# A change to a kernel

A Trainium2 kernel in Tile for eight cores. Each change is traced through the code before it is run; then its result is given, and at the end why.

## The inputs

From the reference program:

~~~python
kernel_name = 'mk_seq_preln_d1_jaxref_r8_ceedd5'
_drawn_inputs = setup_float32
def setup_float32(seed: int=0):
    np.random.seed(seed)
    _w = jnp.asarray
    def _L0_attn_setup():
        import jax, jax.numpy as jnp
        import numpy as np
        DIM = 128
        HEADS = 16
        HEAD_DIM = 64
        WINDOW = 64
        key = jax.random.key(0)
        ks = jax.random.split(key, 9)
        s = lambda fan_in: 1.0 / np.sqrt(fan_in)
        x = jax.random.normal(ks[0], (2, 256, DIM), dtype=jnp.float32)
        W1 = jax.random.uniform(ks[1], (DIM, DIM), jnp.float32, -s(DIM), s(DIM))
        b1 = jax.random.uniform(ks[2], (DIM,), jnp.float32, -s(DIM), s(DIM))
        W2 = jax.random.uniform(ks[3], (DIM, DIM), jnp.float32, -s(DIM), s(DIM))
        b2 = jax.random.uniform(ks[4], (DIM,), jnp.float32, -s(DIM), s(DIM))
        Wg = jax.random.uniform(ks[5], (3 * HEADS * HEAD_DIM, DIM), jnp.float32, -s(DIM), s(DIM))
        bg = jax.random.uniform(ks[6], (3 * HEADS * HEAD_DIM,), jnp.float32, -s(DIM), s(DIM))
        Wo = jax.random.uniform(ks[7], (DIM, HEADS * HEAD_DIM), jnp.float32, -s(HEADS * HEAD_DIM), s(HEADS * HEAD_DIM))
        bo = jax.random.uniform(ks[8], (DIM,), jnp.float32, -s(HEADS * HEAD_DIM), s(HEADS * HEAD_DIM))
        return {'x': x, 'W1': W1, 'b1': b1, 'W2': W2, 'b2': b2, 'Wg': Wg, 'bg': bg, 'Wo': Wo, 'bo': bo}
    _L0_attn_in = _L0_attn_setup()
    def _L0_ffn_setup():
        import jax, jax.numpy as jnp
        import numpy as np
        N_EMBD = 128
        N_STATE = 512
        key = jax.random.key(0)
        k_x, k_w1, k_b1, k_w2, k_b2 = jax.random.split(key, 5)
        x = jax.random.normal(k_x, (4, 256, N_EMBD), dtype=jnp.float32)
        w1 = jax.random.normal(k_w1, (N_EMBD, N_STATE), dtype=jnp.float32) * (1.0 / np.sqrt(N_EMBD))
        b1 = jax.random.normal(k_b1, (N_STATE,), dtype=jnp.float32) * 0.02
        w2 = jax.random.normal(k_w2, (N_STATE, N_EMBD), dtype=jnp.float32) * (1.0 / np.sqrt(N_STATE))
        b2 = jax.random.normal(k_b2, (N_EMBD,), dtype=jnp.float32) * 0.02
        return {'x': x, 'w1': w1, 'b1': b1, 'w2': w2, 'b2': b2}
    _L0_ffn_in = _L0_ffn_setup()
    _d = {'L0_attn_x': _L0_attn_in['x'], 'L0_attn_W1': _L0_attn_in['W1'], 'L0_attn_b1': _L0_attn_in['b1'], 'L0_attn_W2': _L0_attn_in['W2'], 'L0_attn_b2': _L0_attn_in['b2'], 'L0_attn_Wg': _L0_attn_in['Wg'], 'L0_attn_bg': _L0_attn_in['bg'], 'L0_attn_Wo': _L0_attn_in['Wo'], 'L0_attn_bo': _L0_attn_in['bo'], 'L0_ffn_w1': _L0_ffn_in['w1'], 'L0_ffn_b1': _L0_ffn_in['b1'], 'L0_ffn_w2': _L0_ffn_in['w2'], 'L0_ffn_b2': _L0_ffn_in['b2']}
    _x0 = _d['L0_attn_x']
    _d['L0_attn_x'] = jax.random.normal(jax.random.fold_in(jax.random.key(0), 1), (32, 256, 128), dtype=_x0.dtype)
    del _x0
    return _d
def setup_float32(seed=0):
    import zlib
    import numpy as np
    out = dict(_drawn_inputs(seed))
    spreads = {}
    factors = {'L0_attn_W1': 8.0,
     'L0_attn_b1': 8.0,
     'L0_attn_W2': 3.973,
     'L0_attn_b2': 2.733,
     'L0_attn_bo': 8.197,
     'L0_ffn_b1': 5.085,
     'L0_ffn_b2': 3.33}
    for name, (base, spread) in spreads.items():
        noise = np.random.default_rng([zlib.crc32(name.encode()), seed]).standard_normal(out[name].shape)
        drawn = base * np.exp(spread * noise) if base else spread * noise
        out[name] = jnp.asarray(drawn.astype(out[name].dtype))
    for name, factor in factors.items():
        out[name] = (out[name] * factor).astype(out[name].dtype)
    return out
def setup_inputs():
    return {k: jnp.asarray(v).astype(jnp.bfloat16) for k, v in setup_float32(0).items()}
~~~

## The kernel

This version passes the check below.

~~~python
import numpy as np
import ml_dtypes
from concourse import bass, mybir
from concourse.kernels.custom_comms.mesh import tile_mesh_allgather_device
F32 = mybir.dt.float32
BF = mybir.dt.bfloat16
AX = mybir.AxisListType
ALU = mybir.AluOpType
ACT = mybir.ActivationFunctionType
NB = 4
NH = 60
NEG = -1e30
GROUPS = [list(range(8))]
def input_shard_spec():
    return {"L0_attn_x": (("core_a", "core_b", "hbm"), None, None)}
def _const_tables():
    bf = ml_dtypes.bfloat16
    cq = np.zeros((128, 2, 128), np.float32)
    for i in range(192):
        r = i if i < 60 else i - 60 if i < 64 else i - 64 if i < 124 else i - 124 if i < 184 else i - 184
        cq[i % 128, i // 128, r] = 1.0
        cq[i % 128, i // 128, 64 + r] = 1.0
    aug = np.zeros((128, 6, 128), np.float32)
    j = np.arange(128)
    for g in range(2):
        for k, off in ((0, 64), (1, 124), (3, 0), (4, 60), (5, 120)):
            for r in range(NH):
                aug[64 * g + r, k, :] = np.where(j >= off + r, NEG, 0.0)
    msk = np.zeros((128, 3, 128), np.float32)
    for g in range(2):
        for r in range(64):
            msk[64 * g + r, 0, r] = 1.0
            msk[64 * g + r, 1, 64 + r] = 1.0
            msk[64 * g + r, 2, :64] = np.where(np.arange(64) >= r, NEG, 0.0)
            msk[64 * g + r, 2, 64:] = NEG
    sel = np.zeros((128, 4), np.float32)
    for g in range(2):
        for i in range(4):
            sel[64 * g + NH + i, i] = 1.0
    ident = np.eye(128, dtype=np.float32)
    return [np.ascontiguousarray(a.reshape(128, -1)).astype(bf) for a in (cq, aug, msk, ident, sel)]
def kernel(tc, ins, outs):
    nc = tc.nc
    out = outs[0]
    x = ins["L0_attn_x"]
    cq_np, aug_np, msk_np, id_np, sel_np = _const_tables()
    cq_d = nc.inline_tensor(cq_np, "c_cq")
    aug_d = nc.inline_tensor(aug_np, "c_aug")
    msk_d = nc.inline_tensor(msk_np, "c_msk")
    sel_d = nc.inline_tensor(sel_np, "c_sel")
    id_d = nc.inline_tensor(id_np, "c_id")
    with (
        tc.sbuf_pool(name="const", bufs=1) as cp,
        tc.sbuf_pool(name="work", bufs=2) as wp,
        tc.psum_pool(name="ss", bufs=2) as ssp,
        tc.psum_pool(name="mm", bufs=4) as mp,
    ):
        xs = cp.tile([128, 8, 128], BF, name="xs")
        ident = cp.tile([128, 128], BF, name="ident")
        w1n = cp.tile([128, 2, 128], BF, name="w1n")
        wgn = cp.tile([128, 3, 8, 128], BF, name="wgn")
        won = cp.tile([128, 1024], BF, name="won")
        f1 = cp.tile([128, 512], BF, name="f1")
        f2 = cp.tile([128, 4, 128], BF, name="f2")
        augb = cp.tile([128, 6, 128], BF, name="augb")
        aug = cp.tile([128, 4, 6, 128], BF, name="aug")
        sel = cp.tile([128, 4], BF, name="sel")
        self_ = cp.tile([128, 4], F32, name="self_")
        msk = cp.tile([128, 3, 128], BF, name="msk")
        cqs = [cp.tile([128, 2, 128], BF, name=f"cq{i}") for i in range(2)]
        b1 = cp.tile([128, 1], BF, name="b1")
        b2 = cp.tile([128, 1], BF, name="b2")
        bgn = cp.tile([24, 128], BF, name="bgn")
        bqs = cp.tile([128, 8], F32, name="bqs")
        bv = cp.tile([128, 8], BF, name="bv")
        fb1 = cp.tile([128, 4], BF, name="fb1")
        bo_b = cp.tile([128, 128], BF, name="bo_b")
        fb2_b = cp.tile([128, 128], BF, name="fb2_b")
        warm = cp.tile([128, 1], F32, name="warm")
        xsb = xs[:].rearrange("p (b n) d -> p b n d", n=2)
        xf = x[:, :, :].rearrange("b (p n) d -> p b n d", n=2)
        wgf = ins["L0_attn_Wg"][:, :].rearrange("(s p n) d -> p s n d", s=3, n=8)
        nc.sync.dma_start(out=xsb[:, 0], in_=xf[:, 0])
        nc.scalar.dma_start(out=ident[:], in_=id_d[:, :])
        nc.gpsimd.dma_start(out=b1[:], in_=ins["L0_attn_b1"][:].unsqueeze(1))
        nc.sync.dma_start(out=w1n[:, 0], in_=ins["L0_attn_W1"][:, :])
        nc.scalar.dma_start(out=w1n[:, 1], in_=ins["L0_attn_W2"][:, :])
        nc.sync.dma_start(out=wgn[:, 0], in_=wgf[:, 0])
        nc.scalar.dma_start(out=wgn[:, 1], in_=wgf[:, 1])
        nc.gpsimd.dma_start(out=b2[:], in_=ins["L0_attn_b2"][:].unsqueeze(1))
        nc.gpsimd.dma_start(out=bgn[:], in_=ins["L0_attn_bg"][:].rearrange("(n p) -> n p", p=128))
        nc.sync.dma_start(out=msk[:].rearrange("p a b -> p (a b)"), in_=msk_d[:, :])
        nc.sync.dma_start(out=wgn[:, 2], in_=wgf[:, 2])
        nc.sync.dma_start(out=cqs[0][:].rearrange("p a b -> p (a b)"), in_=cq_d[:, :])
        nc.sync.dma_start(out=sel[:], in_=sel_d[:, :])
        nc.sync.dma_start(out=augb[:].rearrange("p a b -> p (a b)"), in_=aug_d[:, :])
        nc.sync.dma_start(out=xsb[:, 1:4], in_=xf[:, 1:4])
        nc.sync.dma_start(out=won[:], in_=ins["L0_attn_Wo"][:, :])
        nc.gpsimd.dma_start(out=bo_b[:], in_=ins["L0_attn_bo"][:].partition_broadcast(128))
        nc.sync.dma_start(out=f1[:], in_=ins["L0_ffn_w1"][:, :])
        nc.sync.dma_start(out=f2[:], in_=ins["L0_ffn_w2"][:, :].rearrange("(p n) d -> p n d", n=4))
        nc.gpsimd.dma_start(out=fb1[:], in_=ins["L0_ffn_b1"][:].rearrange("(p n) -> p n", n=4))
        nc.gpsimd.dma_start(out=fb2_b[:], in_=ins["L0_ffn_b2"][:].partition_broadcast(128))
        nc.gpsimd.memset(warm[:], 0.0)
        nc.scalar.activation(warm[:], warm[:], ACT.Tanh)
        mhalf = cp.tile([128, 8], F32, name="mhalf")
        nc.gpsimd.memset(mhalf[:], -0.5)
        b1h = cp.tile([128, 1], F32, name="b1h")
        nc.gpsimd.tensor_scalar(b1h[:], b1[:], 0.5, None, op0=ALU.mult)
        bgp = cp.tile([24, 2, 8, 8], BF, name="bgp")
        nc.gpsimd.tensor_copy(bgp[:], bgn[:].rearrange("t (g c n) -> t g n c", g=2, n=8))
        wonp = cp.tile([128, 8, 2, 8, 8], BF, name="wonp")
        w12t = cp.tile([128, 2, 128], BF, name="w12t")
        wgt = cp.tile([128, 3, 16, 8, 8], BF, name="wgt")
        wot = cp.tile([128, 8, 128], BF, name="wot")
        ht = [cp.tile([128, 256], BF, name=f"ht{b}") for b in range(NB)]
        vbuf = [cp.tile([128, 2, 8, 65], BF, name=f"v{i}") for i in range(3)]
        pbuf = [cp.tile([128, 2, 512], BF, name=f"pb{i}") for i in range(4)]
        for v in vbuf:
            nc.gpsimd.memset(v[:, :, :, 64:65], 1.0)
        for p in pbuf:
            nc.gpsimd.memset(p[:, :, 0:64], 0.0)
        xb = cp.tile([128, 8, 128], F32, name="xb")
        outt = cp.tile([128, 8, 128], BF, name="outt")
        every = cp.tile([128, 8, 1024], BF, name="every")
        wq = lambda t: wgt[:, 0, 2 * t : 2 * t + 2].rearrange("p a b c -> p (a b c)")
        wk = lambda t: wgt[:, 1, 2 * t : 2 * t + 2].rearrange("p a b c -> p (a b c)")
        def copy(eng, dst, src):
            if eng is nc.scalar:
                nc.scalar.copy(dst, src)
            else:
                eng.tensor_copy(dst, src)
        def mtile(shape, dt, name):
            return mp.tile(shape, dt, name=name, tag="mm")
        def wg_section(s, eng):
            ps = mtile([128, 8, 128], BF, "wps")
            for n in range(8):
                nc.tensor.transpose(ps[:, n], wgn[:, s, n], ident[:])
            for hh, e in enumerate(eng):
                copy(e, wgt[:, s, 8 * hh : 8 * hh + 8], ps[:, :, 64 * hh : 64 * hh + 64].rearrange("p n (h c) -> p h n c", c=8))
        def rstd_of(mv, n, nm):
            r = wp.tile([128, n], F32, name=nm)
            nc.gpsimd.tensor_scalar(r[:], mv[:, :, 1], 1e-5, None, op0=ALU.add)
            nc.gpsimd.tensor_tensor(r[:], r[:], mhalf[:, 0:n], op=ALU.pow)
            return r
        def ln(src, nm, eng):
            st = wp.tile([128, 2, 6], F32, name="st" + nm)
            mv = wp.tile([128, 2, 2], F32, name="mv" + nm)
            for n in range(2):
                nc.vector.bn_stats(st[:, n], src[:, n])
                nc.vector.bn_aggr(mv[:, n], st[:, n])
            r = rstd_of(mv, 2, "rs" + nm)
            xn = wp.tile([128, 2, 128], BF, name="xn" + nm)
            for n in range(2):
                eng.tensor_scalar(xn[:, n], src[:, n], mv[:, n, 0:1], r[:, n : n + 1], op0=ALU.subtract, op1=ALU.mult)
            return xn
        def front(b):
            xn = ln(xs[:, 2 * b : 2 * b + 2], "1", nc.vector if b == 0 else nc.gpsimd)
            yield
            xt = wp.tile([128, 256], BF, name="xt")
            ps = mtile([128, 2, 128], BF, "tps")
            for n in range(2):
                nc.tensor.transpose(ps[:, n], xn[:, n], ident[:])
            nc.scalar.copy(xt[:].rearrange("d (p n) -> d n p", n=2), ps[:])
            yield
            z = mtile([128, 256], F32, "z")
            nc.tensor.matmul(z[:], lhsT=w12t[:, 0], rhs=xt[:], start=True, stop=True)
            th = wp.tile([128, 256], F32, name="th")
            zb = wp.tile([128, 256], F32, name="zb")
            nc.scalar.activation(th[:], z[:], ACT.Tanh, bias=b1h[:, 0:1], scale=0.5)
            if b == 0:
                nc.vector.tensor_scalar(zb[:], z[:], b1[:, 0:1], None, op0=ALU.add)
            else:
                nc.scalar.activation(zb[:], z[:], ACT.Identity, bias=b1[:, 0:1])
            uu = wp.tile([128, 256], BF, name="uu")
            if b == 0:
                nc.vector.scalar_tensor_tensor(uu[:], th[:], 1.0, zb[:], op0=ALU.add, op1=ALU.mult)
            else:
                nc.gpsimd.tensor_scalar(th[:], th[:], 1.0, None, op0=ALU.add)
                nc.gpsimd.tensor_tensor(uu[:], th[:], zb[:], op=ALU.mult)
            yield
            hp = mtile([128, 256], F32, "hp")
            nc.tensor.matmul(hp[:], lhsT=w12t[:, 1], rhs=uu[:], start=True, stop=True)
            nc.scalar.activation(ht[b][:], hp[:], ACT.Identity, bias=b2[:, 0:1], scale=0.5)
        qk = {}
        def proj(u, part):
            b, half = divmod(u, 2)
            if part == 0:
                qk[u] = (wp.tile([128, 4, 256], BF, name="qt", bufs=4), wp.tile([128, 4, 256], BF, name="kt", bufs=4))
            qt, kt = qk[u]
            kind, i = (("q", 0), ("k", 0), ("v", 0), ("q", 1), ("k", 1), ("v", 1))[part]
            if kind == "q":
                ps = mtile([128, 2, 256], F32, "qp")
                for n in range(2):
                    nc.tensor.matmul(ps[:, n], lhsT=wq(4 * half + 2 * i + n), rhs=ht[b][:], start=n == 0, stop=True, skip_group_check=True)
                for n in range(2):
                    t = 4 * half + 2 * i + n
                    nc.scalar.activation(qt[:, 2 * i + n], ps[:, n], ACT.Identity, bias=bqs[:, t : t + 1], scale=0.125)
            elif kind == "k":
                ps = mtile([128, 2, 256], F32, "kp")
                for n in range(2):
                    nc.tensor.matmul(ps[:, n], lhsT=wk(4 * half + 2 * i + n), rhs=ht[b][:], start=n == 0, stop=True, skip_group_check=True)
                nc.scalar.copy(kt[:, 2 * i : 2 * i + 2], ps[:])
            else:
                ps = mtile([128, 8, 64], F32, "vp")
                nc.tensor.matmul(
                    ps[:].rearrange("p a b -> p (a b)"),
                    lhsT=ht[b][:, 128 * i : 128 * i + 128],
                    rhs=wgt[:, 2, 8 * half : 8 * half + 8].rearrange("p a b c -> p (a b c)"),
                    start=True,
                    stop=True,
                )
                nc.scalar.copy(vbuf[u % 3][:, i, :, 0:64], ps[:])
        gs = [slice(64 * g, 64 * g + 64) for g in range(2)]
        def smax(k):
            u, i = divmod(k, 4)
            qt, kt = qk[u]
            s = ssp.tile([128, 2, 512], F32, name="s", tag="ss")
            mm = lambda g, o, l, r, st: nc.tensor.matmul(s[:, g, o], lhsT=l, rhs=r, start=st, stop=True, skip_group_check=True)
            for g in range(2):
                mm(g, slice(0, 192), qt[gs[g], i, 0:128], kt[gs[g], i, 0:192], True)
            for g in range(2):
                mm(g, slice(192, 448), qt[gs[g], i, 128:256], kt[gs[g], i, :], False)
            for g in range(2):
                mm(g, slice(64, 192), msk[gs[g], 0], msk[gs[g], 2], False)
            for g in range(2):
                mm(g, slice(384, 448), msk[gs[g], 0], msk[gs[g], 2, 0:64], False)
            for g in range(2):
                mm(g, slice(128, 192), msk[gs[g], 1], msk[gs[g], 2, 0:64], False)
            cq = cqs[u % 2]
            for qb, (lo, hi) in enumerate(((0, 192), (192, 448))):
                nc.vector.tensor_reduce(
                    cq[:, qb].rearrange("p (g c) -> p g c", g=2)[:, :, NH + i],
                    s[:, :, lo:hi],
                    axis=AX.X,
                    op=ALU.max,
                    negate=True,
                )
        zt = {}
        def zbuild(u):
            z = wp.tile([128, 256], BF, name="zt")
            ps = mtile([128, 2, 128], BF, "zps")
            for qb in range(2):
                nc.tensor.transpose(ps[:, qb], cqs[u % 2][:, qb], ident[:])
            nc.scalar.copy(z[:], ps[:].rearrange("p a b -> p (a b)"))
            zt[u] = z
        ACOLS = ((64, 124, 3, -64), (124, 184, 4, -64), (184, 256, 5, -64), (0, 60, 0, 192), (60, 64, 1, 192), (64, 256, 2, 192))
        def scoret(k):
            u, i = divmod(k, 4)
            qt, kt = qk[u]
            z = zt[u]
            s = ssp.tile([128, 2, 512], F32, name="st_", tag="ss")
            mm = lambda g, o, l, r, st: nc.tensor.matmul(s[:, g, o], lhsT=l, rhs=r, start=st, stop=True, skip_group_check=True)
            for g in range(2):
                mm(g, slice(0, 192), kt[gs[g], i, 128:256], qt[gs[g], i, 64:256], True)
            for g in range(2):
                mm(g, slice(192, 448), kt[gs[g], i, 0:128], qt[gs[g], i, :], False)
            for lo, hi, j, sh in ACOLS:
                for g in range(2):
                    mm(g, slice(lo + sh, hi + sh), aug[gs[g], i, j], z[gs[g], lo:hi], False)
            nc.scalar.activation(pbuf[k % 4][:, :, 64:512], s[:, :, 0:448], ACT.Exp)
        ot = {}
        ons = {}
        def pv(k):
            u, i = divmod(k, 4)
            p = pbuf[k % 4]
            o = mtile([128, 4, 65], F32, "o")
            v = vbuf[u % 3]
            for qb in range(2):
                for g in range(2):
                    c = 2 * qb + g
                    h = 2 * i + g
                    nc.tensor.matmul(o[:, c], lhsT=p[:, g, 256 + 128 * qb : 384 + 128 * qb], rhs=v[:, 0, h], start=c == 0, stop=False, skip_group_check=True)
                    nc.tensor.matmul(o[:, c], lhsT=p[:, g, 128 * qb : 128 * qb + 128], rhs=v[:, 1, h], start=False, stop=True, skip_group_check=True)
            rl = wp.tile([128, 4, 1], F32, name="rl")
            nc.vector.reciprocal(rl[:], o[:, :, 64:65])
            on = wp.tile([128, 4, 64], BF, name="on", bufs=3)
            nc.vector.tensor_tensor(on[:], o[:, :, 0:64], rl[:].broadcast_to([128, 4, 64]), op=ALU.mult)
            ons[k] = on
        def otr(k):
            u, i = divmod(k, 4)
            b, half = divmod(u, 2)
            on = ons.pop(k)
            if half == 0 and i == 0:
                ot[b] = wp.tile([128, 8, 256], BF, name="ot", bufs=3)
            ps = mtile([128, 2, 128], BF, "ops")
            for qb in range(2):
                nc.tensor.transpose(ps[:, qb], on[:, 2 * qb : 2 * qb + 2].rearrange("p a b -> p (a b)"), ident[:])
            nc.vector.tensor_copy(ot[b][:, 4 * half + i], ps[:].rearrange("p a b -> p (a b)"))
        mid = {}
        def tail_a(b, early=None):
            y = mtile([128, 2, 128], F32, "y")
            otb = ot[b][:].rearrange("c t (p n) -> c t n p", n=2)
            for t in range(8):
                for n in range(2):
                    nc.tensor.matmul(
                        y[:, n], lhsT=otb[:, t, n], rhs=wot[:, t],
                        start=n == 0 and t == 0, stop=t == 7, skip_group_check=True,
                    )
                if t == 6 and early is not None:
                    early()
            x2 = wp.tile([128, 2, 128], F32, name="x2")
            nc.vector.tensor_tensor(x2[:], y[:], xb[:, 2 * b : 2 * b + 2], op=ALU.add)
            yield
            xn = ln(x2, "2", nc.vector if b == NB - 1 else nc.gpsimd)
            yield
            xt = wp.tile([128, 256], BF, name="xt2", bufs=4)
            ps = mtile([128, 2, 128], BF, "tps2")
            for n in range(2):
                nc.tensor.transpose(ps[:, n], xn[:, n], ident[:])
            copy(nc.vector if b == NB - 1 else nc.scalar, xt[:], ps[:].rearrange("p a b -> p (a b)"))
            x3 = wp.tile([128, 2, 128], F32, name="x3", bufs=4)
            nc.gpsimd.tensor_tensor(x3[:], x2[:], fb2_b[:].unsqueeze(1).broadcast_to([128, 2, 128]), op=ALU.add)
            mid[b] = (xt, x3)
        f1v = f1[:].rearrange("p (c n) -> p n c", n=4)
        def tail_b(b):
            xt, x3 = mid[b]
            gt = wp.tile([128, 4, 256], BF, name="gt")
            for c2 in range(2):
                ps = mtile([128, 2, 256], F32, "fp")
                for n in range(2):
                    nc.tensor.matmul(ps[:, n], lhsT=f1v[:, 2 * c2 + n], rhs=xt[:], start=n == 0, stop=True, skip_group_check=True)
                for n in range(2):
                    c = 2 * c2 + n
                    nc.scalar.activation(gt[:, c], ps[:, n], ACT.Gelu, bias=fb1[:, c : c + 1])
            yo = mtile([128, 2, 128], F32, "yo")
            for n in range(2):
                for c in range(4):
                    nc.tensor.matmul(yo[:, n], lhsT=gt[:, c, 128 * n : 128 * n + 128], rhs=f2[:, c], start=n == 0 and c == 0, stop=c == 3, skip_group_check=True)
            nc.vector.tensor_tensor(outt[:, 2 * b : 2 * b + 2], yo[:], x3[:], op=ALU.add)
        def wo_setup():
            ps = mtile([128, 8, 128], BF, "wops")
            for t in range(8):
                nc.tensor.transpose(ps[:, t], wonp[:, t].rearrange("p g n c -> p (g n c)"), ident[:])
            nc.scalar.copy(wot[:], ps[:])
            yield
            bop = mtile([128, 128], F32, "bop")
            for t in range(8):
                nc.tensor.matmul(bop[:], lhsT=bv[:, t : t + 1].broadcast_to([128, 128]), rhs=wot[:, t], start=t == 0, stop=t == 7)
            bob = cp.tile([128, 128], F32, name="bob")
            nc.vector.tensor_tensor(bob[:], bop[:], bo_b[:], op=ALU.add)
            nc.gpsimd.tensor_tensor(xb[:], xs[:], bob[:].unsqueeze(1).broadcast_to([128, 8, 128]), op=ALU.add)
        def run(gen):
            for _ in gen:
                pass
        ps = mtile([128, 2, 128], BF, "w12ps")
        for n in range(2):
            nc.tensor.transpose(ps[:, n], w1n[:, n], ident[:])
        nc.scalar.copy(w12t[:], ps[:])
        f = front(0)
        next(f)
        wg_section(0, (nc.scalar, nc.vector))
        next(f)
        wg_section(1, (nc.scalar, nc.vector))
        next(f)
        bps = mtile([128, 24], BF, "bps")
        nc.tensor.transpose(bps[:], bgp[:].rearrange("t g n c -> t (g n c)"), ident[0:24, 0:24])
        nc.vector.tensor_scalar(bqs[:], bps[:, 0:8], 0.125, None, op0=ALU.mult)
        nc.vector.tensor_copy(bv[:], bps[:, 16:24])
        run(f)
        nc.gpsimd.tensor_copy(cqs[1][:], cqs[0][:])
        nc.gpsimd.tensor_copy(self_[:], sel[:])
        wonv = won[:].rearrange("p (t g c n) -> p t g n c", t=8, g=2, n=8)
        for i in range(4):
            nc.gpsimd.tensor_scalar(aug[:, i], augb[:], self_[:, i : i + 1], None, op0=ALU.add)
        for t in range(8):
            nc.gpsimd.tensor_copy(wonp[:, t], wonv[:, t])
        proj(0, 0)
        proj(0, 1)
        proj(0, 3)
        proj(0, 4)
        bg = []
        bg.append(front(1))
        NK = 8 * NB
        sched = {}
        for u in range(1, 2 * NB):
            for part, d in ((0, 0), (1, 1), (2, 1), (3, 2), (4, 3), (5, 3)):
                sched.setdefault(4 * u - 9 + d, []).append((u, part))
        ET = mybir.EngineType
        with tc.manual_schedule(engines={ET.PE, ET.Activation, ET.DVE}):
            for k in range(-7, NK):
                if k >= 0:
                    pv(k)
                if k >= 1:
                    otr(k - 1)
                if k % 4 == 1 and (k + 3) // 4 < 2 * NB:
                    zbuild((k + 3) // 4)
                if 0 <= k + 2 < NK:
                    scoret(k + 2)
                if k + 7 < NK:
                    smax(k + 7)
                for u, part in sched.get(k, ()):
                    proj(u, part)
                if k == -6:
                    wg_section(2, (nc.scalar, nc.vector))
                if k == -4:
                    proj(0, 2)
                if k == -3:
                    proj(0, 5)
                    bg.append(wo_setup())
                if k in (-1, 7):
                    bg.append(front((k + 1) // 8 + 2))
                if k >= 8 and k % 8 == 0:
                    bg.append(tail_a(k // 8 - 1))
                if bg:
                    if next(bg[0], 0) == 0:
                        bg.pop(0)
            while bg:
                run(bg.pop(0))
            tl = tail_a(NB - 1, lambda: otr(NK - 1))
            next(tl)
            for b in range(NB - 1):
                tail_b(b)
            run(tl)
            tail_b(NB - 1)
        tile_mesh_allgather_device(
            tc, every[:], outt[:].rearrange("p a b -> p (a b)"), "R p f -> S p R f", replica_groups=GROUPS
        )
        nc.sync.dma_start(
            out=out[:, :, :].rearrange("(r b) (p n) d -> p (r b) (n d)", r=8, n=2),
            in_=every[:].rearrange("p r (b m) -> p (r b) m", m=256),
        )
~~~

## The check

Each version is built for the chip and then run in the instruction-level simulator with its race detector on. The run must end, and the outputs must be finite and agree with the reference within bounds. A version can fail by a data race, a semaphore race, a deadlock, NaN or inf, wrong values, a read of memory that it has not written, or a refusal by the build. The simulator fills memory that was never written with NaN and refuses most reads of bytes that still belong to an earlier tile. Tile gives a tile its slot at its first write; tiles of one tag take their slots in the order in which the code first writes them, while other ready work may be reordered; a deadlock over slots is found when the kernel is built. The race detector takes semaphore waits and drains, with what follows from them, as order. Queue order serves between TensorE's matmuls and transposes, except in the row-tile case below; on another engine it does not order a compute instruction's write after an earlier compute instruction's read, whatever the distance. It also counts as data races, when nothing orders them, two engines on one PSUM bank and 32-partition quadrant, reads included; two matmuls from different row tiles of one tiling mode into one bank and quadrant; and two Pool instructions in which different Q7 cores both read or both write the same 16 partitions, the cores being counted from each operand's start partition. A wait on an engine's compute instruction covers its earlier compute instructions. Most reads of SBUF or PSUM bytes last written under another tensor's name are refused, padding included.

## Change 1, to the kernel above

~~~diff
--- before.py
+++ after.py
@@ -91,7 +91,8 @@
         nc.gpsimd.dma_start(out=bgn[:], in_=ins["L0_attn_bg"][:].rearrange("(n p) -> n p", p=128))
         nc.sync.dma_start(out=msk[:].rearrange("p a b -> p (a b)"), in_=msk_d[:, :])
         nc.sync.dma_start(out=wgn[:, 2], in_=wgf[:, 2])
-        nc.sync.dma_start(out=cqs[0][:].rearrange("p a b -> p (a b)"), in_=cq_d[:, :])
+        for c in cqs:
+            nc.sync.dma_start(out=c[:].rearrange("p a b -> p (a b)"), in_=cq_d[:, :])
         nc.sync.dma_start(out=sel[:], in_=sel_d[:, :])
         nc.sync.dma_start(out=augb[:].rearrange("p a b -> p (a b)"), in_=aug_d[:, :])
         nc.sync.dma_start(out=xsb[:, 1:4], in_=xf[:, 1:4])
@@ -143,25 +144,32 @@
             nc.gpsimd.tensor_scalar(r[:], mv[:, :, 1], 1e-5, None, op0=ALU.add)
             nc.gpsimd.tensor_tensor(r[:], r[:], mhalf[:, 0:n], op=ALU.pow)
             return r
-        def ln(src, nm, eng):
+        def ln_stats(src, nm):
             st = wp.tile([128, 2, 6], F32, name="st" + nm)
             mv = wp.tile([128, 2, 2], F32, name="mv" + nm)
             for n in range(2):
                 nc.vector.bn_stats(st[:, n], src[:, n])
+            for n in range(2):
                 nc.vector.bn_aggr(mv[:, n], st[:, n])
-            r = rstd_of(mv, 2, "rs" + nm)
+            return mv, rstd_of(mv, 2, "rs" + nm)
+        def ln_apply(src, nm, eng, mv, r):
             xn = wp.tile([128, 2, 128], BF, name="xn" + nm)
             for n in range(2):
                 eng.tensor_scalar(xn[:, n], src[:, n], mv[:, n, 0:1], r[:, n : n + 1], op0=ALU.subtract, op1=ALU.mult)
             return xn
         def front(b):
-            xn = ln(xs[:, 2 * b : 2 * b + 2], "1", nc.vector if b == 0 else nc.gpsimd)
+            src = xs[:, 2 * b : 2 * b + 2]
+            mv, r = ln_stats(src, "1")
+            yield
+            xn = ln_apply(src, "1", nc.vector if b == 0 else nc.gpsimd, mv, r)
+            yield
             yield
             xt = wp.tile([128, 256], BF, name="xt")
             ps = mtile([128, 2, 128], BF, "tps")
             for n in range(2):
                 nc.tensor.transpose(ps[:, n], xn[:, n], ident[:])
             nc.scalar.copy(xt[:].rearrange("d (p n) -> d n p", n=2), ps[:])
+            yield
             yield
             z = mtile([128, 256], F32, "z")
             nc.tensor.matmul(z[:], lhsT=w12t[:, 0], rhs=xt[:], start=True, stop=True)
@@ -178,6 +186,7 @@
             else:
                 nc.gpsimd.tensor_scalar(th[:], th[:], 1.0, None, op0=ALU.add)
                 nc.gpsimd.tensor_tensor(uu[:], th[:], zb[:], op=ALU.mult)
+            yield
             yield
             hp = mtile([128, 256], F32, "hp")
             nc.tensor.matmul(hp[:], lhsT=w12t[:, 1], rhs=uu[:], start=True, stop=True)
@@ -274,6 +283,8 @@
                     nc.tensor.matmul(o[:, c], lhsT=p[:, g, 128 * qb : 128 * qb + 128], rhs=v[:, 1, h], start=False, stop=True, skip_group_check=True)
             rl = wp.tile([128, 4, 1], F32, name="rl")
             nc.vector.reciprocal(rl[:], o[:, :, 64:65])
+            if k >= 1:
+                otr(k - 1)
             on = wp.tile([128, 4, 64], BF, name="on", bufs=3)
             nc.vector.tensor_tensor(on[:], o[:, :, 0:64], rl[:].broadcast_to([128, 4, 64]), op=ALU.mult)
             ons[k] = on
@@ -302,7 +313,10 @@
             x2 = wp.tile([128, 2, 128], F32, name="x2")
             nc.vector.tensor_tensor(x2[:], y[:], xb[:, 2 * b : 2 * b + 2], op=ALU.add)
             yield
-            xn = ln(x2, "2", nc.vector if b == NB - 1 else nc.gpsimd)
+            mv, r = ln_stats(x2, "2")
+            yield
+            xn = ln_apply(x2, "2", nc.vector if b == NB - 1 else nc.gpsimd, mv, r)
+            yield
             yield
             xt = wp.tile([128, 256], BF, name="xt2", bufs=4)
             ps = mtile([128, 2, 128], BF, "tps2")
@@ -333,6 +347,7 @@
             for t in range(8):
                 nc.tensor.transpose(ps[:, t], wonp[:, t].rearrange("p g n c -> p (g n c)"), ident[:])
             nc.scalar.copy(wot[:], ps[:])
+            yield
             yield
             bop = mtile([128, 128], F32, "bop")
             for t in range(8):
@@ -348,21 +363,21 @@
             nc.tensor.transpose(ps[:, n], w1n[:, n], ident[:])
         nc.scalar.copy(w12t[:], ps[:])
         f = front(0)
-        next(f)
+        for _ in range(4):
+            next(f)
         wg_section(0, (nc.scalar, nc.vector))
         next(f)
+        next(f)
         wg_section(1, (nc.scalar, nc.vector))
-        next(f)
         bps = mtile([128, 24], BF, "bps")
         nc.tensor.transpose(bps[:], bgp[:].rearrange("t g n c -> t (g n c)"), ident[0:24, 0:24])
         nc.vector.tensor_scalar(bqs[:], bps[:, 0:8], 0.125, None, op0=ALU.mult)
         nc.vector.tensor_copy(bv[:], bps[:, 16:24])
         run(f)
-        nc.gpsimd.tensor_copy(cqs[1][:], cqs[0][:])
         nc.gpsimd.tensor_copy(self_[:], sel[:])
         wonv = won[:].rearrange("p (t g c n) -> p t g n c", t=8, g=2, n=8)
         for i in range(4):
-            nc.gpsimd.tensor_scalar(aug[:, i], augb[:], self_[:, i : i + 1], None, op0=ALU.add)
+            nc.vector.tensor_scalar(aug[:, i], augb[:], self_[:, i : i + 1], None, op0=ALU.add)
         for t in range(8):
             nc.gpsimd.tensor_copy(wonp[:, t], wonv[:, t])
         proj(0, 0)
@@ -381,8 +396,6 @@
             for k in range(-7, NK):
                 if k >= 0:
                     pv(k)
-                if k >= 1:
-                    otr(k - 1)
                 if k % 4 == 1 and (k + 3) // 4 < 2 * NB:
                     zbuild((k + 3) // 4)
                 if 0 <= k + 2 < NK:
~~~

### Trace

1. The diff, hunk by hunk.
 - Constants: both `cqs` tiles are loaded by DMA from `cq_d`; later the Pool copy `cqs[1] <- cqs[0]` goes.
 - `ln` splits into `ln_stats` (tags st, mv, rs; all `bn_stats` before all `bn_aggr`) and `ln_apply` (tag xn).
 - `front`: yields added after the statistics, after the apply, after the `xt` copy and after `uu`.
 - `pv(k)` now calls `otr(k - 1)` between the reciprocal and the multiply; the call in the main loop goes.
 - `tail_a`: two more yields. `wo_setup`: one more yield.
 - Prologue: `front(0)` is advanced by 4, then 2 steps, then `run(f)`.
 - The four `aug` adds move from Pool to VectorE.

2. The `cqs` loads. Both tiles are `[128, 2, 128]` BF and the source is `[128, 256]` BF, as for the former single load. The first writers of `cqs[1]` elements are now the DMA and then `smax(k)` for odd u at columns `NH + i`. `zbuild(u)` transposes `cqs[u % 2]` whole, and every element is covered by the DMA. Dropping the Pool copy leaves no reader without a writer, and Tile draws the edge from the DMA to the first `tensor_reduce`. This closes on `for c in cqs:` with its `dma_start`.

3. `aug` on VectorE. The operands are `augb` BF in SBUF, a `[128, 1]` F32 slice of `self_` and an SBUF BF output of `[128, 6, 128]`. The VectorE page allows a per-partition pointer scalar of its own dtype. Only one tensor input is present, so the two-input quadrant hang does not apply, and all operands start at partition 0. `self_` is still written by `nc.gpsimd.tensor_copy(self_[:], sel[:])` before it. Legal.

4. `ln_stats`. For n = 0 and 1, `st[:, n]` is written, then `mv[:, n]` from it. Every `mv` entry is written before `rstd_of` reads `mv[:, :, 1]`. Values are the same as with the interleaved loop. `mv` and `r` now live across a yield, but bg runs only its head generator until it ends, so at most one set is open with `bufs=2`. Nothing fails here.

5. `pv` with `otr` inside. Is a PSUM slot cycle possible in the tag "mm" with 4 slots? Within `pv(k)`, `o` is written first, then `ops` of `otr(k - 1)`; `o` is freed by the multiply, which comes on VectorE after the copy out of `ops`. `ops` needs the on tile of k-1, written in the previous trip. So `o` and `ops` hold two slots and the other tiles are freed by earlier work. For k = 1, `ons.pop(0)` finds the tile stored by `pv(0)`; for k = 31, `otr(30)` runs, and `otr(31)` runs through the lambda in `tail_a(NB - 1, ...)`, before t = 7 reads `ot[3][:, 7]`. For k = 8, `otr(7)` runs inside `pv(8)`, ahead of `tail_a(0)` in the same trip. No trip is lost.

6. Prologue steps of `front(0)`. Step 1 gives the statistics, 2 the apply, 3 nothing, 4 the `xt` copy; then `wg_section(0)`; 5 nothing, 6 z to `uu`; then `wg_section(1)`; `run(f)` takes 7 (nothing) and 8, which writes `ht[0]`. `proj(0, 0)` comes after. `bqs` is written before it too. `ht[0]` is sound.

7. How many loop trips does `front(1)` now need? The loop advances bg by one `next` a trip, at the bottom: `if next(bg[0], 0) == 0: bg.pop(0)`. A yield gives None, so the generator is not popped until it ends. There are seven yields now, so the eighth step holds `hp` and `nc.scalar.activation(ht[b][:], hp[:], ...)`. Formerly there were three yields and `ht[1]` came on the fourth step, at k = -4.
 - k = -7: statistics. k = -6: apply. k = -5: nothing. k = -4: `xt`. k = -3: nothing. k = -2: z, th, `uu`. k = -1: nothing. k = 0: `ht[1]`.

8. When is `ht[1]` first read? `sched.setdefault(4 * u - 9 + d, [])` is unchanged. For u = 2, b = 1 and half = 0: part 0 falls on 8 - 9 + 0 = -1, parts 1 and 2 on 0, part 3 on 1, parts 4 and 5 on 2. `proj(2, 0)` at k = -1 runs `nc.tensor.matmul(ps[:, n], lhsT=wq(...), rhs=ht[b][:], ...)` with b = 1. At k = 0 the `proj` calls also precede the `if bg:` line, so `proj(2, 1)` and `proj(2, 2)` read `ht[1]` ahead of its write as well.

9. Could another line write `ht[1]` earlier? `ht` is created by `cp.tile(...)` with no memset, and the only writer is the last line of `front`. Could Tile move the write ahead of the read? The dependence follows the order traced: the read at k = -1 comes first and the later activation becomes a write after a read. Besides, PE and Activation are in `manual_schedule`, so the code order holds there. So the matmul of `proj(2, 0)` takes its moving operand from bytes of a tile without any write.

10. The other batches, by the same count. `front(1)` ends at k = 0. `wo_setup`, appended at -3, has two yields and takes k = 1, 2, 3. `front(2)`, appended at -1, runs from k = 4 to 11, whereas u = 4 reads `ht[2]` from 16 - 9 = 7. `front(3)`, appended at 7, runs from 12 to 19, whereas u = 6 reads `ht[3]` from 15. All three later batches are read too early. The tails queue behind these and are drained by `while bg`, so `mid` exists before `tail_b`.

11. Weighing. The early read of `ht[1]` is certain on every schedule and is the first met, at k = -1. Its form may vary: the tile gets its slot only at its first write, so a refusal by the build is conceivable, and NaN would follow if the read were let through. The nearest description is a read of memory never written, and the forecast is that the version fails so.

Verdict before the run: it reads memory that it has not written, or goes out of bounds (chance of passing: 3 in 100).

### Result

The version read memory that it had not written, or went out of bounds.

~~~text
concourse.bass_interp.WorkerFailure: Worker process crashed during simulation: 1 (exit code 1), 2 (exit code 1), 3 (exit code 1), 4 (exit code 1), 5 (exit code 1), 6 (exit code 1), 7 (exit code 1), 8 (exit code 1)
Worker 1 raised RuntimeError: Attempt to read data for sbuf tensor ht1_164 (id: 37) accessed memory that's uninitialized
(The other workers' errors are in this exception's `raised`, and on stderr.)
~~~

## Trying a fix

Steps 7 to 9 found this fault: `ht1` in the message is `ht[1]`, read by `proj(2, 0)` at k = -1 and written only at k = 0. The repair here supplies two generator steps per trip, which also cures the late `ht[2]` and `ht[3]` of step 10.

~~~diff
--- before.py
+++ after.py
@@ -416,6 +416,6 @@
                 if k >= 8 and k % 8 == 0:
                     bg.append(tail_a(k // 8 - 1))
-                if bg:
-                    if next(bg[0], 0) == 0:
+                for _ in range(2):
+                    if bg and next(bg[0], 0) == 0:
                         bg.pop(0)
             while bg:
~~~

The eight steps of `front` now fill four trips: `ht[1]` is written at k = -4, `ht[2]` at 2 and `ht[3]` at 10, ahead of the reads from -1, 7 and 15. `wo_setup` ends at -2 and `tail_a(0)` runs at 11 to 13. Each matrix batch keeps its former trip, so pressure on the four `mm` slots hardly moves. What is left is a hidden fault in the moved `otr` call or the VectorE `aug` adds, which looks unlikely. Chance of passing: 91 in 100.

The patched version passed the check.

The run confirms that `ht[1]`, `ht[2]` and `ht[3]` now come before their readers, and that the moved `otr` call and the `aug` adds pass with it; neither was tested alone, and the patched version was not run on a chip. The patch cures the fault. It gives up the trip boundary between statistics and apply in `front`: both steps now fall back to back in one trip. A step at mid-trip and one at its end would keep them apart (not run). Nor are two steps a trip the only repair: with the empty steps of `front` and `wo_setup` dropped and one step a trip, `ht[1]`, `ht[2]` and `ht[3]` would by the count be written at k = -3, 4 and 11, still ahead of their readers (not run).

## Why change 1 failed

The rule is in the code: `proj` reads `ht[b]` on trips fixed by `4 * u - 9 + d`, so `front(b)` must have ended before them. Three yields at one step a trip had ensured that, with `ht[1]` written at k = -4.

A chip would be harmed: by the code, the matmul would use whatever bytes lay there, giving wrong queries (not run).

The trace in hindsight. Steps 7 and 8 decided it, and both recount correctly. Step 10 is false where it says the tails "are drained by `while bg`": once `front(3)` ends at k = 19, `tail_a(0)` takes five steps in trips 20 to 24, `tail_a(1)` trips 25 to 29 and `tail_a(2)` trips 30 and 31, so only the last three steps of `tail_a(2)` remain for that loop. Its late `ht[2]` and `ht[3]` (k = 11 against 7, 19 against 15) are true; the patched version writes them at k = 2 and 10. Step 10 is also false where it says that all three later batches are read too early: `wo_setup` ends at k = 3, and outside it `wot` and `xb` are first read by `tail_a(0)` at k = 20, so only `ht[2]` and `ht[3]` are late. Step 5 is false, without effect on its conclusion, where it puts `tail_a(0)` in the same trip as `otr(7)`: trip 8 only appends it, and by the count above its first step comes at k = 20. Step 9 rested partly on a guess about what `manual_schedule` does, which is not printed. The result settles step 11's doubt: the build let the read through and the simulator refused it before any NaN.

To carry over. When yields are added to a generator that a loop advances one step per trip, recount the trip of its last write, queueing behind other generators included, against the fixed trip of the first read.
